# A change to a kernel

A Trainium2 kernel in raw Bass. Each change is traced through the code before it is run; then its result is given, and at the end why.

## The inputs

From the reference program:

~~~python
kernel_name = 'mk_xattn_seq_d4_seqx_r8_d3ba6f'
~~~

The reference program's inputs, by name, type and shape:

~~~text
x: float32 [32, 64, 256]
ctx_2048: float32 [32, 64, 256]
mask_1x1xSxS2_fc1: float32 [1, 1, 64, 64]
mask_Bx1xSxS2_ff1: float32 [32, 1, 64, 64]
mask_BxS2_bf1: bool [32, 64]
L0_xattn_ln1_s: float32 [256]
L0_xattn_ln1_b: float32 [256]
L0_xattn_w_qkv: float32 [256, 768]
L0_xattn_b_qkv: float32 [768]
L0_xattn_w_ao: float32 [256, 256]
L0_xattn_b_ao: float32 [256]
L0_xattn_ln2_s: float32 [256]
L0_xattn_ln2_b: float32 [256]
L0_xattn_w_q: float32 [256, 256]
L0_xattn_b_q: float32 [256]
L0_xattn_w_kv: float32 [256, 512]
L0_xattn_b_kv: float32 [512]
L0_xattn_w_co: float32 [256, 256]
L0_xattn_b_co: float32 [256]
L0_xattn_ln3_s: float32 [256]
L0_xattn_ln3_b: float32 [256]
L0_xattn_w1: float32 [256, 1024]
L0_xattn_b1: float32 [1024]
L0_xattn_w2: float32 [1024, 256]
L0_xattn_b2: float32 [256]
L1_xattn_ln1_w: float32 [256]
L1_xattn_ln1_b: float32 [256]
L1_xattn_ln2_w: float32 [256]
L1_xattn_ln2_b: float32 [256]
L1_xattn_maa_x: float32 [256]
L1_xattn_maa_w1: float32 [256, 160]
L1_xattn_maa_w2: float32 [5, 32, 256]
L1_xattn_maa_stack: float32 [1, 5, 256]
L1_xattn_time_decay: float32 [256]
L1_xattn_td_w1: float32 [256, 64]
L1_xattn_td_w2: float32 [64, 256]
L1_xattn_u: float32 [32, 8, 1]
L1_xattn_Wr: float32 [256, 256]
L1_xattn_Wk: float32 [256, 256]
L1_xattn_Wv: float32 [256, 256]
L1_xattn_Wg: float32 [256, 256]
L1_xattn_Wo: float32 [256, 256]
L1_xattn_gn_w: float32 [256]
L1_xattn_gn_b: float32 [256]
L1_xattn_ffn_maa_k: float32 [256]
L1_xattn_ffn_maa_r: float32 [256]
L1_xattn_Wfk: float32 [256, 256]
L1_xattn_Wfr: float32 [256, 256]
L1_xattn_Wfv: float32 [256, 256]
L2_xattn_ln1_scale: float32 [256]
L2_xattn_ln1_offset: float32 [256]
L2_xattn_wq1: float32 [256, 2048]
L2_xattn_bq1: float32 [2048]
L2_xattn_wk1: float32 [256, 2048]
L2_xattn_bk1: float32 [2048]
L2_xattn_wv1: float32 [256, 2048]
L2_xattn_bv1: float32 [2048]
L2_xattn_wo1: float32 [2048, 256]
L2_xattn_bo1: float32 [256]
L2_xattn_bias_k1: float32 [1, 1, 16, 128]
L2_xattn_bias_v1: float32 [1, 1, 16, 128]
L2_xattn_ln2_scale: float32 [256]
L2_xattn_ln2_offset: float32 [256]
L2_xattn_wq2: float32 [256, 2048]
L2_xattn_bq2: float32 [2048]
L2_xattn_wk2: float32 [256, 2048]
L2_xattn_bk2: float32 [2048]
L2_xattn_wv2: float32 [256, 2048]
L2_xattn_bv2: float32 [2048]
L2_xattn_wo2: float32 [2048, 256]
L2_xattn_bo2: float32 [256]
L2_xattn_bias_k2: float32 [1, 1, 16, 128]
L2_xattn_bias_v2: float32 [1, 1, 16, 128]
L2_xattn_ln_mlp_scale: float32 [256]
L2_xattn_ln_mlp_offset: float32 [256]
L2_xattn_w_fc1: float32 [256, 1024]
L2_xattn_b_fc1: float32 [1024]
L2_xattn_w_fc2: float32 [1024, 256]
L2_xattn_b_fc2: float32 [256]
L3_xattn_ln1_w: float32 [256]
L3_xattn_ln1_b: float32 [256]
L3_xattn_q_w: float32 [256, 256]
L3_xattn_q_b: float32 [256]
L3_xattn_k_w: float32 [256, 256]
L3_xattn_k_b: float32 [256]
L3_xattn_v_w: float32 [256, 256]
L3_xattn_v_b: float32 [256]
L3_xattn_cproj_w: float32 [256, 256]
L3_xattn_cproj_b: float32 [256]
L3_xattn_ln2_w: float32 [256]
L3_xattn_ln2_b: float32 [256]
L3_xattn_fc_w: float32 [256, 1024]
L3_xattn_fc_b: float32 [1024]
L3_xattn_proj_w: float32 [1024, 256]
L3_xattn_proj_b: float32 [256]
~~~

## The kernel

This version passes the check below. Parts that the changes do not touch are left out, as marked.

~~~python
import numpy as np
import concourse.bass as bass
from concourse import mybir
from contextlib import ExitStack
P = 128
D = 256
KT = D // P
NSEQ, SEQ = 32, 64
CHUNKS = 4
NB = NSEQ // CHUNKS
TOK = NB * SEQ
NT = TOK // P
HF = 4 * D
MT = HF // P
# ... lines 15 to 17 left out
H2 = 16
KX = SEQ + 1
# ... lines 20 to 25 left out
QK_OWN = [(0, True), (0, False), (1, True), (1, False)]
# ... lines 27 to 43 left out
NCOL = _at
ROWS = ["L0_bv_s", "L0_b_ao", "L0_bv_c", "L0_b_co", "L0_b2", "L2_bo1", "L2_bo2", "L2_bf2",
# ... lines 46 to 52 left out
NCONST = _at
WRES = [("L0_qkv", KT * 3 * D), ("L0_ao", KT * D), ("L0_q", KT * D), ("L0_kv", KT * 2 * D), ("L0_co", KT * D),
        ("L1_m1", KT * 160), ("L1_m2a", D), ("L1_m2b", D), ("L1_td1", KT * 64), ("L1_td2", D),
        ("L1_W", 8 * KT * D), ("L3_qkv", 3 * KT * D), ("L3_c", KT * D)]
WAT = {}
_at = 0
for _n, _w in WRES:
    WAT[_n] = (_at, _w)
    _at += _w
NWRES = _at
def build(nc, t_x, t_ctx, t_state, t_ltor, t_cross, t_bmask, t_cols, t_rows, t_consts, t_wres, t_mlp,
# ... lines 64 to 68 left out
    ctx = ExitStack()
    with ctx:
        def sb(name, cols, dt=f32):
            return ctx.enter_context(nc.sbuf_tensor(name, [P, cols], dt))[:, :]
        def view(ap, pat, **kw):
            return ap.rearrange(pat, **kw)
        cols = sb("cols", NCOL)
        rows = view(sb("rows", len(ROWS) * D), "p (r d) -> p r d", d=D)
        consts = sb("consts", NCONST)
        wres = sb("wres", NWRES)
        mlp_w = sb("mlp_w", KT * HF + MT * D)
        X = view(sb("X", NT * D), "p (t d) -> p t d", d=D)
        xn = view(sb("xn", NT * D), "p (t d) -> p t d", d=D)
        gn = xn.rearrange("p t d -> p (t d)").rearrange("p (c n) -> p c n", c=KT)
        ctxT = view(sb("ctxT", KT * TOK), "p (k n) -> p k n", k=KT)
        hT = view(sb("hT", KT * TOK), "p (k n) -> p k n", k=KT)
# ... lines 85 to 92 left out
        m_self = sb("m_self", SEQ)
        m_cross = view(sb("m_cross", NT * SEQ), "p (t k) -> p t k", t=NT)
        m_key8 = view(sb("m_key8", NT * SEQ, mybir.dt.uint8), "p (t k) -> p t k", t=NT)
# ... lines 96 to 99 left out
        s0 = view(sb("s0", KT * NB * S8), "p (k b j) -> p k b j", k=KT, b=NB)
        bst = view(sb("bst", NT * 6), "p (t s) -> p t s", t=NT)
        mv = view(sb("mv", NT * 2), "p (t s) -> p t s", t=NT)
        rstd = sb("rstd", NT)
# ... lines 104 to 112 left out
        def carve(layer, n):
            at = used.get(layer, 0)
            used[layer] = at + n
            assert used[layer] <= ARENA, (layer, used[layer])
            return arena[:, at:at + n]
        kbd = view(carve("att", KT * HG * TOK), "p (g h n) -> p g h n", g=KT, h=HG)
        T = view(carve("att", TR * TOK), "p (s h k) -> p s h k", s=TR, h=HG)
# ... lines 120 to 125 stand in the diff
        zA = carve("l1", TOK)
        zB = carve("l1", TOK)
        tw = carve("l1", TOK)
# ... lines 129 to 137 left out
        q2 = view(carve("l2", 2 * TOK), "p (s n) -> p s n", s=2)
# ... lines 139 to 142 left out
        c2T = view(carve("l2", H2 * TOK), "p (h n) -> p h n", h=H2)
        wo2 = view(carve("l2", H2 * D), "p (h d) -> p h d", h=H2)
        bank = [ctx.enter_context(nc.psum_tensor(f"bank{i}", [P, 512], f32)) for i in range(8)]
        RING = 6
        def col(name, k=0):
            return cols[:, COL[name] + k:COL[name] + k + 1]
        def row(name):
            return rows[:, ROWS.index(name), :]
# ... lines 151 to 156 left out
        ident = const("ident")
        sel = view(const("sel"), "p (j c) -> p j c", j=S8)
        hmask = const("headmask")
        w1 = view(mlp_w[:, 0:KT * HF], "p (k n) -> p k n", k=KT)
        w2 = view(mlp_w[:, KT * HF:], "p (m n) -> p m n", m=MT)
# ... lines 162 to 169 stand in the diff
            qk_mm qk_T kbd_dve kbd_pool v_mm v_bd att_scores att_scaled att_masked att_max att_sub att_exp
            att_tp att_PT att_pv att_out proj_mm
            mlp_up_mm mlp_act
# ... lines 173 to 175 left out
            l2_dbv l2_q_mm l2_q l2_k_mm l2_k l2_kb l2_v_mm l2_v l2_scores l2_max l2_sub l2_exp l2_prob_a
            l2_prob_b l2_rden l2_tp l2_PT l2_pv l2_c""".split()
        loop_sems = [sem(n) for n in names]
# ... lines 179 to 201 stand in the diff
                def take(pe, tag, stage, n):
                    i = ring["n"] % RING
                    ring["n"] += 1
                    if ring["freed"][i]:
                        pe.wait_ge(S[ring["freed"][i][0]], ring["freed"][i][1])
                    ring["freed"][i] = (stage, n)
                    ring["at"][tag] = i
                    return bank[i]
                def held(tag):
                    return bank[ring["at"][tag]]
# ... lines 212 to 227 stand in the diff
                            last = mm(b[0:rows_out, :], w[:, k, m0:m0 + rows_out], src[:, k, :],
                                      start=(k == 0), stop=(k == w.shape[1] - 1))
                        last.then_inc(S[signal], 1)
                    def out_proj(site, w, src, nk, before):
                        for t in range(NT):
                            before(t)
                            b = take(pe, ("proj", site, t), "x_updated", NT * site + t + 1)
                            for k in range(nk):
# ... lines 236 to 267 stand in the diff
                            if s < U:
                                g, t, n = s // NT, s % NT, U * a + s
                                if s == 0:
                                    pe.wait_ge(S["qk_T"], 4 * a + (2 if own else 3))
                                    pe.wait_ge(S["kbd_dve"], HG * (a + 1))
                                if s == NT:
                                    pe.wait_ge(S["qk_T"], 4 * a + 4)
                                    pe.wait_ge(S["kbd_pool"], HG * (a + 1))
# ... lines 276 to 282 stand in the diff
                                    last = mm(b[h * SEQ:(h + 1) * SEQ, :], qT[:, g, q0:q0 + SEQ], kbd[:, g, :, q0:q0 + SEQ],
                                              start=True, stop=True)
                                last.then_inc(S["att_scores"], 1)
                            if LAG <= s < U + LAG:
# ... lines 287 to 289 left out
                                for h in range(4):
                                    last = nc.tensor.transpose(b[:, h * P:(h + 1) * P],
                                                               T[:, n % TR, 2 * h:2 * h + 2, :].rearrange("p h k -> p (h k)"), ident)
                                last.then_inc(S["att_tp"], 1)
                            if s >= LAG + 1:
# ... lines 295 to 300 left out
                                for h in range(4):
                                    o = slice(32 * h, 32 * h + 32)
                                    for half in range(2):
                                        mm(b[o, half * SEQ:(half + 1) * SEQ], vbd[:, 2 * t + half, 4 * g + h, :],
                                           PTs[:, n % 2, h, half * SEQ:(half + 1) * SEQ], start=True, stop=True,
                                           tile_position=(0, 32 * h))
# ... lines 307 to 331 stand in the diff
                    m1 = weight("L1_m1")
                    pe.wait_ge(S["l1_xm0"], KT)
# ... lines 334 to 392 left out
                    for c in range(KT):
                        pe.wait_ge(S["l1_gn"], c + 1)
                        b = take(pe, ("gn", c), "l1_gn_T", c + 1)
                        for t in range(NT):
                            last = nc.tensor.transpose(b[:, t * P:(t + 1) * P], gn[:, c, t * P:(t + 1) * P], ident)
# ... lines 398 to 405 left out
                    for t in range(NT):
                        b = take(pe, ("rr", t), "l1_rr", t + 1)
                        for k in range(KT):
                            last = mm(b[:, 0:D], xm[:, 1, k, t * P:(t + 1) * P], l1w[:, 6, k, :], start=(k == 0), stop=(k == KT - 1))
                        last.then_inc(S["l1_rr_mm"], 1)
                    pe.wait_ge(S["l1_kk"], KT)
                    out_proj(4, l1w[:, 7], aT, KT, lambda t: None)
                    def cross2(z, L, site):
                        def head_w(n):
# ... lines 415 to 420 stand in the diff
                            w = head_w(n)
                            pe.wait_ge(S[f"w2_in{n % 3}"], 32 * (n // 3 + 1))
                            linear(("k2", n), w[:, 1], ctxT, 0, "l2_k_mm", "l2_k", n + 1)
                            b = take(pe, ("v2", n), "l2_v", n + 1)
                            for t in range(NT):
                                for k in range(KT):
                                    last = mm(b[:, t * P:(t + 1) * P], ctxT[:, k, t * P:(t + 1) * P], w[:, 2, k, :],
                                              start=(k == 0), stop=(k == KT - 1))
                            last.then_inc(S["l2_v_mm"], 1)
                        def scores(h):
                            n = H2 * z + h
                            pe.wait_ge(S["l2_q"], n + 1)
                            pe.wait_ge(S["l2_k"], n + 1)
                            pe.wait_ge(S["l2_kb"], n + 1)
                            b = take(pe, ("s2", n), "l2_sub", n + 1)
                            for t in range(NT):
                                for half in range(2):
                                    q0 = t * P + half * SEQ
                                    last = mm(b[half * SEQ:(half + 1) * SEQ, t * KX:(t + 1) * KX], q2[:, n % 2, q0:q0 + SEQ],
                                              k2[:, n % 2, 2 * t + half, :], start=True, stop=True)
                            last.then_inc(S["l2_scores"], 1)
                        def turn(h):
                            n = H2 * z + h
                            pe.wait_ge(S["l2_prob_a"], n + 1)
                            pe.wait_ge(S["l2_prob_b"], n + 1)
                            b = take(pe, ("tp2", n), "l2_PT", n + 1)
                            for t in range(NT):
                                last = nc.tensor.transpose(b[:, t * P:(t + 1) * P], pbd[:, n % 2, t, :], ident)
                            last.then_inc(S["l2_tp"], 1)
                        def weigh(h):
                            n = H2 * z + h
                            pe.wait_ge(S["l2_PT"], n + 1)
                            pe.wait_ge(S["l2_v"], n + 1)
                            b = take(pe, ("pv2", n), "l2_c", n + 1)
# ... lines 455 to 493 stand in the diff
                            if n == (0 if own else KT):
                                norm(L, ln_s, ln_b)
                            act.wait_ge(S["qk_mm"], 4 * a + n + 1)
                            out, b = (kT, bk) if key else (qT, bq)
                            A(out[:, m, :], held(("qk", a, n))[:, :], ACT.Identity, bias=col(b, m)).then_inc(S["qk_T"], 1)
# ... lines 499 to 510 left out
                    def mlp(m, bias, func):
# ... lines 512 to 535 left out
                    for c in range(KT):
                        act.wait_ge(S["l1_dec_mm"], c + 1)
                        A(dtmp[:, c, :], held(("dec", c))[:, :], ACT.Exp, bias=col("L1_time_decay", c)).then_inc(S["l1_dec"], 1)
                        act.wait_ge(S["l1_dec"], 2 * c + 1)
                        A(wdec[:, c, :].rearrange("p (b s) -> p b s", s=SLOT)[:, :, 1:SLOT],
                          dtmp[:, c, :].rearrange("p (b s) -> p b s", s=SEQ), ACT.Exp, scale=-1.0).then_inc(S["l1_dec"], 1)
# ... lines 542 to 548 stand in the diff
                        act.wait_ge(S["l1_var"], c + 1)
                        A(gn_sd, gn_var, ACT.Sqrt).then_inc(S["l1_sd"], 1)
# ... lines 551 to 568 left out
                    def cross2(z, L, bq, bk, ln_s, ln_b):
                        def query(h):
                            n = H2 * z + h
                            act.wait_ge(S["l2_q_mm"], n + 1)
                            if n >= 2:
                                act.wait_ge(S["l2_scores"], n - 1)
                            A(q2[:, n % 2, :], held(("q2", n))[:, :], ACT.Identity, bias=col(bq, h)).then_inc(S["l2_q"], 1)
                        def keys(h):
                            n = H2 * z + h
                            act.wait_ge(S["l2_k_mm"], n + 1)
                            if n == 0:
                                act.wait_ge(S["x_updated"], 5 * NT)
                            if n >= 2:
                                act.wait_ge(S["l2_scores"], n - 1)
                            A(k2[:, n % 2, :, 0:SEQ], held(("k2", n))[:, :].rearrange("p (b k) -> p b k", b=NB), ACT.Identity,
                              bias=col(bk, h)).then_inc(S["l2_k"], 1)
# ... lines 585 to 597 stand in the diff
                            A(PT2[:, n % 2].rearrange("p t q -> p (t q)"), held(("tp2", n))[:, :], ACT.Copy).then_inc(S["l2_PT"], 1)
                    cross2(0, 5, "L2_bq1", "L2_bk1", "L2_ln1_s", "L2_ln1_b")
# ... lines 600 to 606 left out
                def _(dve):
                    V = nc.vector
                    steps = [0]
                    def settle(ins):
                        steps[0] += 1
# ... lines 612 to 617 stand in the diff
                                dve.wait_ge(S["proj_mm"], NT * site + t + 1)
                                y = held(("proj", site, t))[:, 0:D]
# ... lines 620 to 624 left out
                                if biased is not None:
                                    dve.wait_ge(S["x_biased"], biased + 1)
                                V.tensor_tensor(X[:, t, :], X[:, t, :], y, ALU.add).then_inc(S["x_updated"], 1)
                            if 1 <= s <= NT and L is not None:
# ... lines 629 to 641 stand in the diff
                        for h in range(HG):
                            V.tensor_scalar(kbd[:, 0, h, :], kT[:, 0, :], hmask[:, h:h + 1], None, ALU.mult).then_inc(S["kbd_dve"], 1)
                        def values():
                            for g in range(NT // 2):
                                dve.wait_ge(S["v_mm"], 2 * a + g + 1)
                                for half in range(2):
                                    for par in range(2):
                                        src = held(("v", a, g))[half * SEQ:(half + 1) * SEQ, :].rearrange(
                                            "p (t h r d) -> p t h r d", t=2, h=8, r=2)[:, :, :, par, :]
                                        brow = row(bv)[half * SEQ:(half + 1) * SEQ, :].rearrange(
                                            "p (h r d) -> p h r d", h=8, r=2)[:, :, par, :].unsqueeze(1).to_broadcast([SEQ, 2, 8, 16])
                                        dst = vbd[par * SEQ:(par + 1) * SEQ, 4 * g + half:4 * g + half + 3:2, :, par * 16:(par + 1) * 16]
                                        V.tensor_tensor(dst, src, brow, ALU.add).then_inc(S["v_bd"], 1)
# ... lines 655 to 657 left out
                        for s in range(U + LAG + 1):
# ... lines 659 to 674 left out
                            if s >= LAG + 1:
# ... lines 676 to 678 left out
                                b = held(("pv", n))
                                settle(V.reciprocal(rden[:, n % 2, :], b[:, P:2 * P]))
# ... lines 681 to 687 stand in the diff
                    attention(1, "L0_bv_c", lambda t: m_cross[:, t, :])
# ... lines 689 to 695 stand in the diff
                        V.tensor_tensor(o[:, :, 1:SEQ], h[:, :, 0:SEQ - 1], h[:, :, 1:SEQ], ALU.subtract)
                        settle(V.tensor_tensor(o[:, :, 0:1], st, h[:, :, 0:1], ALU.subtract))
                    dve.wait_ge(S["ctxT_ready"], KT)
                    shift(3, 1)
# ... lines 700 to 706 stand in the diff
                        for c in range(KT):
                            dve.wait_ge(S["l1_y_mm"], KT * i + c + 1)
# ... lines 709 to 762 left out
                    for c in range(KT):
                        dve.wait_ge(S["l1_gn_T"], c + 1)
                        dve.wait_ge(S["l1_rkvg"], 4 * KT)
                        V.tensor_tensor(aT[:, c, :], dtmp[:, c, :], gateT[:, c, :], ALU.mult).then_inc(S["l1_gated"], 1)
                    renew(3, None, 4)
                    shift(4, 0)
                    for k, name in enumerate(("L1_fmk", "L1_fmr")):
# ... lines 770 to 776 stand in the diff
                        dve.wait_ge(S["l1_relu"], c + 1)
                        V.tensor_tensor(aT[:, c, :], dtmp[:, c, :], dtmp[:, c, :], ALU.mult).then_inc(S["l1_kk"], 1)
                    renew(4, None, 5, gate=True)
                    def cross2(z, biv):
                        def value(h):
                            n = H2 * z + h
                            dve.wait_ge(S["l2_v_mm"], n + 1)
# ... lines 784 to 828 left out
                def _(pool):
                    G = nc.gpsimd
                    steps = [0]
                    def settle(ins):
                        steps[0] += 1
                        ins.then_inc(S["pool_step"], 1)
                        pool.wait_ge(S["pool_step"], steps[0])
                    def power(out, var, n, signal):
                        settle(G.tensor_scalar(out, var, 1.0, EPS, ALU.mult, ALU.add))
                        G.tensor_tensor(out, out, neghalf.to_broadcast([P, n]), ALU.pow).then_inc(S[signal], 1)
                    def norm(L):
                        for t in range(NT):
                            pool.wait_ge(S["ln_mv"], NT * L + t + 1)
                            if L:
                                pool.wait_ge(S["ln_xn"], NT * (L - 1) + t + 1)
# ... lines 844 to 850 stand in the diff
                        pool.wait_ge(S["qk_T"], 4 * a + (3 if a == 0 else 2))
                        for h in range(HG):
                            G.tensor_scalar(kbd[:, 1, h, :], kT[:, 1, :], hmask[:, h:h + 1], 1.0, ALU.mult, ALU.mult).then_inc(S["kbd_pool"], 1)
                        U = KT * NT
                        for s in range(U + 1):
# ... lines 856 to 860 left out
                            if s >= 1:
                                n = U * a + s - 1
                                pool.wait_ge(S["att_max"], n + 1)
                                G.tensor_tensor(T[:, n % TR], T[:, n % TR], nmax[:, n % TR, :].unsqueeze(2).to_broadcast([P, HG, SEQ]), ALU.add)\
                                    .then_inc(S["att_sub"], 1)
                    pool.wait_ge(s_small, SMALL)
# ... lines 867 to 873 stand in the diff
                    G.tensor_scalar(a_key, m_key, -1.0, NEG_BIG, ALU.add, ALU.mult).then_inc(S["masks_ready"], 1)
                    pool.wait_ge(S["masks_ready"], 3)
# ... lines 876 to 879 left out
                    norm(2)
                    bias(2, "L0_b2")
# ... lines 882 to 888 stand in the diff
                            G.tensor_tensor(o[:, :, 1:SEQ], h[:, :, 0:SEQ - 1], h[:, :, 1:SEQ], ALU.subtract).then_inc(S[signal], 1)
                            G.tensor_tensor(o[:, :, 0:1], st, h[:, :, 0:1], ALU.subtract).then_inc(S[signal], 1)
                    pool.wait_ge(S["ctxT_ready"], KT)
                    pool.wait_ge(S["x_updated"], 3 * NT)
                    G.memset(wdec.rearrange("p k (b s) -> p (k b) s", s=SLOT)[:, :, 0:1], 0.0).then_inc(S["slots_zero"], 1)
# ... lines 894 to 942 left out
                    attention(2, lambda t: a_key[:, t, :])
                    norm(9)
# ... lines 945 to 963 stand in the diff
                            .then_inc(S[f"w2_in{n % 3}"], 16)
                    for n in range(3):
                        head_weights(n)
                    sp.wait_ge(S["x_updated"], 3 * NT)
                    sp.dma_start(mlp_w, t_mlp[1]).then_inc(S["mlp_in"], 16)
                    sp.wait_ge(S["x_updated"], 5 * NT)
                    sp.dma_start(flat(wo2), t_wo2[0]).then_inc(S["wo_in"], 16)
                    for n in range(3, 2 * H2):
                        if n == H2 + 3:
                            sp.wait_ge(S["x_updated"], 6 * NT)
                            sp.dma_start(flat(wo2), t_wo2[1]).then_inc(S["wo_in"], 16)
# ... lines 975 to 983 stand in the diff
    p = np.arange(P)
    sel = np.zeros((P, S8, P), np.float32)
# ... lines 986 to 995 left out
    return np.concatenate([parts[n].astype(np.float32) for n, _ in CONSTS], axis=1)
def kernel(**inputs):
# ... lines 998 to 1037 left out
    cols = np.concatenate([vec[n].reshape(-1, P).T for n in COL2 + COL8 + COL16], axis=1)
    rows = np.concatenate([vec[n].reshape(-1) for n in ROWS])
    m2 = L(1, "maa_w2")
    wres = {
# ... lines 1042 to 1050 left out
    wres = np.concatenate([wres[n] for n, _ in WRES], axis=1)
    mlp = np.stack([np.concatenate([rows_on_partitions(a), rows_on_partitions(b)], axis=1) for a, b in
                    ((L(0, "w1"), L(0, "w2")), (L(2, "w_fc1"), L(2, "w_fc2")), (L(3, "fc_w"), L(3, "proj_w")))])
    w2, b2, wo2 = [], [], []
# ... lines 1055 to 1059 left out
    arrays = {
        "x_in": tokens(x), "ctx_in": tokens(enc), "state": st,
        "ltor": g("mask_1x1xSxS2_fc1").reshape(SEQ, SEQ), "cross": tokens(g("mask_Bx1xSxS2_ff1").reshape(NSEQ, SEQ, SEQ)),
        "bmask": g("mask_BxS2_bf1").view(np.uint8).reshape(CHUNKS, NT, 2, SEQ).transpose(0, 2, 1, 3).reshape(CHUNKS, 2, NT * SEQ),
# ... lines 1064 to 1069 stand in the diff
    out = nc.dram_tensor("out_0", (CHUNKS, P, NT * D), mybir.dt.float32, kind="ExternalOutput").ap()
    build(nc, *args, out)
    r = run(nc, [{f"in_{k}": v for k, v in arrays.items()}], core_ids=[0]).results[0]["out_0"]
    return r.reshape(CHUNKS, P, NT, D).transpose(0, 2, 1, 3).reshape(NSEQ, SEQ, D)
~~~

## The check

Each version is built for the chip and then run in the instruction-level simulator with its race detector on. The run must end, and the outputs must be finite and agree with the reference within bounds. A version can fail by a data race, a semaphore race, a deadlock, NaN or inf, wrong values, a read of memory that it has not written, or a refusal by the build. The simulator fills memory that was never written with NaN and refuses most reads of bytes that still belong to an earlier tile. The race detector takes semaphore waits and drains, with what follows from them, as order. Queue order serves between TensorE's matmuls and transposes, except in the row-tile case below; on another engine it does not order a compute instruction's write after an earlier compute instruction's read, whatever the distance. It also counts as data races, when nothing orders them, two engines on one PSUM bank and 32-partition quadrant, reads included; two matmuls from different row tiles of one tiling mode into one bank and quadrant; and two Pool instructions in which different Q7 cores both read or both write the same 16 partitions, the cores being counted from each operand's start partition. A wait on an engine's compute instruction covers its earlier compute instructions. Most reads of SBUF or PSUM bytes last written under another tensor's name are refused, padding included.

## Change 1, to the kernel above

~~~diff
--- before.py
+++ after.py
@@ -120,6 +120,7 @@
         PTs = view(carve("att", 2 * TOK), "p (s h q) -> p s h q", s=2, h=4)
         rden = view(carve("att", 2 * P), "p (s q) -> p s q", s=2)
         ctx_tok = view(carve("att", NT * D), "p (t d) -> p t d", t=NT)
+        x_first = view(carve("att", NT * D), "p (t d) -> p t d", t=NT)
         gT = view(carve("mlp", MT * TOK), "p (m n) -> p m n", m=MT)
         sxT = view(carve("l1", KT * TOK), "p (k n) -> p k n", k=KT)
         xm = view(carve("l1", 2 * KT * TOK), "p (s k n) -> p s k n", s=2, k=KT)
@@ -162,8 +163,9 @@
         l1w = view(weight("L1_W", 1)[:, 0, :], "p (w k n) -> p w k n", w=8, k=KT)
         def sem(name):
             return ctx.enter_context(nc.semaphore(name))
-        s_small, s_wl0, s_wl1, s_wl3, s_once = map(sem, ("vectors_in", "w_l0_in", "w_l1_in", "w_l3_in", "preset"))
-        names = """x_in ctx_in state_in mask_in mlp_in wo_in w2_in0 w2_in1 w2_in2 out_done
+        s_small, s_qkv, s_wl0, s_wl1, s_wl3, s_once, s_ctx0, s_chunk0 = map(
+            sem, ("vectors_in", "w_qkv_in", "w_l0_in", "w_l1_in", "w_l3_in", "preset", "ctx0_in", "chunk0_in"))
+        names = """next_in mlp_in wo_in w2_in0 w2_in1 w2_in2 out_done
             masks_ready slots_zero ctx_tp ctxT_ready
             dve_step pool_step act_step
             ln_mv ln_rstd ln_xn ln_tp ln_hT x_biased x_updated
@@ -179,23 +181,42 @@
         S = dict(zip(names, loop_sems))
         nums = [s.num for s in loop_sems]
         assert nums == list(range(nums[0], nums[0] + len(nums)))
+        def flat(ap):
+            return ap.rearrange("p a b -> p (a b)")
+        def load_chunk(queue, c, first, rest):
+            queue.dma_start(flat(ctx_tok), c(t_ctx)).then_inc(first, 16)
+            queue.dma_start(flat(x_first), c(t_x)).then_inc(rest, 16)
+            queue.dma_start(flat(m_cross), c(t_cross)).then_inc(rest, 16)
+            for half in range(2):
+                queue.dma_start(flat(m_key8[half * SEQ:(half + 1) * SEQ]),
+                                c(t_bmask)[half, :].partition_broadcast(SEQ)).then_inc(rest, 16)
+            queue.dma_start(s0.rearrange("p k b j -> p (k b j)"), c(t_state)).then_inc(rest, 16)
+        def load_weights(queue, s, first, last):
+            a, b = WAT[first][0], WAT[last][0] + WAT[last][1]
+            queue.dma_start(wres[:, a:b], t_wres[:, a:b]).then_inc(s, 16)
         with nc.Block() as block:
             @block.sync
             def _(sp):
-                sp.dma_start(consts, t_consts).then_inc(s_small, 16)
-                sp.dma_start(cols, t_cols).then_inc(s_small, 16)
-                sp.dma_start(m_self[0:SEQ, :], t_ltor).then_inc(s_small, 16)
-                sp.dma_start(m_self[SEQ:P, :], t_ltor).then_inc(s_small, 16)
-                sp.dma_start(rows.rearrange("p r d -> p (r d)"), t_rows.partition_broadcast(P)).then_inc(s_small, 16)
-                for s, first, last in ((s_wl0, "L0_qkv", "L0_co"), (s_wl1, "L1_m1", "L1_W"), (s_wl3, "L3_qkv", "L3_c")):
-                    a, b = WAT[first][0], WAT[last][0] + WAT[last][1]
-                    sp.dma_start(wres[:, a:b], t_wres[:, a:b]).then_inc(s, 16)
+                sp.dma_start(consts[:, 0:P], t_consts[:, 0:P]).then_inc(s_small, 16)
+                load_chunk(sp, lambda t: t[0], s_ctx0, s_chunk0)
+                load_weights(sp, s_wl1, "L1_m1", "L1_W")
+            @block.scalar
+            def _(act):
+                act.dma_start(cols, t_cols).then_inc(s_small, 16)
+                load_weights(act, s_qkv, "L0_qkv", "L0_qkv")
+                act.dma_start(m_self[0:SEQ, :], t_ltor).then_inc(s_small, 16)
+                act.dma_start(m_self[SEQ:P, :], t_ltor).then_inc(s_small, 16)
+                act.dma_start(consts[:, P:], t_consts[:, P:]).then_inc(s_small, 16)
+                act.dma_start(rows.rearrange("p r d -> p (r d)"), t_rows.partition_broadcast(P)).then_inc(s_small, 16)
+                load_weights(act, s_wl0, "L0_ao", "L0_co")
+                load_weights(act, s_wl3, "L3_qkv", "L3_c")
             @block.gpsimd
             def _(pool):
                 nc.gpsimd.memset(neghalf, -0.5).then_inc(s_once, 1)
                 nc.gpsimd.memset(vbd, 0.0).then_inc(s_once, 1)
                 nc.gpsimd.memset(pbd, 0.0).then_inc(s_once, 1)
-        SMALL, ONCE = 5 * 16, 3
+        SMALL, ONCE = 6 * 16, 3
+        CHUNK0 = 5 * 16
         with nc.Fori(0, CHUNKS) as chunk:
             with nc.Block() as block:
                 ring = {"n": 0, "freed": [None] * RING, "at": {}}
@@ -212,16 +233,46 @@
                 @block.tensor
                 def _(pe):
                     mm = nc.tensor.matmul
-                    def transposes(tag, src, need, tp, used_by, n_used):
-                        b = [take(pe, (tag, k), used_by, n_used + k + 1) for k in range(KT)]
+                    def transposes():
+                        b = [take(pe, ("ctx", k), "ctxT_ready", k + 1) for k in range(KT)]
                         for t in range(NT):
-                            need(t)
                             for k in range(KT):
-                                last = nc.tensor.transpose(b[k][:, t * P:(t + 1) * P], src[:, t, k * P:(k + 1) * P], ident)
+                                last = nc.tensor.transpose(b[k][:, t * P:(t + 1) * P], ctx_tok[:, t, k * P:(k + 1) * P], ident)
                                 if t == NT - 1:
-                                    last.then_inc(S[tp], 1)
-                    def norm(L):
-                        transposes(("ln", L), xn, lambda t: pe.wait_ge(S["ln_xn"], NT * L + t + 1), "ln_tp", "ln_hT", KT * L)
+                                    last.then_inc(S["ctx_tp"], 1)
+                    def norm(L, before_last=None):
+                        b = [take(pe, ("ln", L, half), "ln_hT", 2 * KT * L + KT * (half + 1)) for half in range(2)]
+                        for t in range(NT):
+                            if t == NT - 1 and before_last:
+                                before_last()
+                            pe.wait_ge(S["ln_xn"], NT * L + t + 1)
+                            for k in range(KT):
+                                o = k * TOK // 2 + t % 2 * P
+                                last = nc.tensor.transpose(b[t // 2][:, o:o + P], xn[:, t, k * P:(k + 1) * P], ident)
+                                if t % 2:
+                                    last.then_inc(S["ln_tp"], 1)
+                    def norm_and_linears(L, jobs):
+                        banks = {}
+                        def half(job, part):
+                            tag, w, m0, signal, used_by, n = job
+                            if part == 0:
+                                banks[tag] = take(pe, tag, used_by, n)
+                            h = slice(part * TOK // 2, (part + 1) * TOK // 2)
+                            for k in range(KT):
+                                last = mm(banks[tag][:, h], w[:, k, m0:m0 + P], hT[:, k, h], start=(k == 0), stop=(k == KT - 1))
+                            if part:
+                                last.then_inc(S[signal], 1)
+                        early = len(jobs) // 2
+                        def before_last():
+                            pe.wait_ge(S["ln_hT"], 2 * KT * L + KT)
+                            for job in jobs[:early]:
+                                half(job, 0)
+                        norm(L, before_last)
+                        for job in jobs[early:]:
+                            half(job, 0)
+                        pe.wait_ge(S["ln_hT"], 2 * KT * (L + 1))
+                        for job in jobs:
+                            half(job, 1)
                     def linear(tag, w, src, m0, signal, used_by, n, rows_out=P):
                         b = take(pe, tag, used_by, n)
                         for k in range(w.shape[1]):
@@ -236,32 +287,28 @@
                                 last = mm(b[:, 0:D], src[:, k, t * P:(t + 1) * P], w[:, k, :],
                                           start=(k == 0), stop=(k == nk - 1))
                             last.then_inc(S["proj_mm"], 1)
-                    def values(a, wv, kv_src):
-                        for g in range(NT // 2):
-                            b = take(pe, ("v", a, g), "v_bd", 8 * a + 4 * (g + 1))
-                            for i in range(2):
-                                t = 2 * g + i
-                                for k in range(KT):
-                                    last = mm(b[:, i * D:(i + 1) * D], kv_src[:, k, t * P:(t + 1) * P], wv[:, k, :],
-                                              start=(k == 0), stop=(k == KT - 1))
-                            last.then_inc(S["v_mm"], 1)
+                    def values(a, wv, kv_src, g):
+                        b = take(pe, ("v", a, g), "v_bd", 8 * a + 4 * (g + 1))
+                        for i in range(2):
+                            t = 2 * g + i
+                            for k in range(KT):
+                                last = mm(b[:, i * D:(i + 1) * D], kv_src[:, k, t * P:(t + 1) * P], wv[:, k, :],
+                                          start=(k == 0), stop=(k == KT - 1))
+                        last.then_inc(S["v_mm"], 1)
                     def attention(a, L, site, wq, wk, wv, kv_src, w_out):
                         def project(m, key, n):
                             w, src = (wk, kv_src) if key else (wq, hT)
                             linear(("qk", a, n), w, src, m * P, "qk_mm", "qk_T", 4 * a + n + 1)
                         own = kv_src is hT
                         if own:
-                            norm(L)
-                            pe.wait_ge(S["ln_hT"], KT * (L + 1))
-                            project(0, True, 0)
-                            project(0, False, 1)
-                            project(1, True, 2)
+                            norm_and_linears(L, [(("qk", a, n), wk if key else wq, m * P, "qk_mm", "qk_T", 4 * a + n + 1)
+                                                 for n, (m, key) in enumerate(QK_OWN[:3])])
                         else:
                             project(0, True, 0)
                             project(1, True, 1)
-                            norm(L)
-                            values(a, wv, kv_src)
-                            pe.wait_ge(S["ln_hT"], KT * (L + 1))
+                            norm(L, lambda: values(a, wv, kv_src, 0))
+                            values(a, wv, kv_src, 1)
+                            pe.wait_ge(S["ln_hT"], 2 * KT * (L + 1))
                             project(0, False, 2)
                         U = KT * NT
                         for s in range(U + LAG + 1):
@@ -276,7 +323,8 @@
                                 if s == 2:
                                     project(1, False, 3)
                                     if own:
-                                        values(a, wv, kv_src)
+                                        for i in range(NT // 2):
+                                            values(a, wv, kv_src, i)
                                 b = take(pe, ("s", n), "att_scaled", n + 1)
                                 for h in range(2):
                                     q0 = t * P + h * SEQ
@@ -307,25 +355,28 @@
                                     last = mm(b[o, P:2 * P], const("ones2"), PTs[:, n % 2, h, :], start=True, stop=True,
                                               tile_position=(0, 32 * h))
                                 last.then_inc(S["att_pv"], 1)
+                        if a == 0:
+                            pe.wait_ge(s_wl0, 16)
                         out_proj(site, w_out, aT, KT, lambda t: pe.wait_ge(S["att_out"], U * a + NT + t + 1))
                     def mlp(m, L, site):
                         pe.wait_ge(S["mlp_in"], 16 * (m + 1))
-                        pe.wait_ge(S["ln_hT"], KT * (L + 1))
-                        for i in range(MT):
+                        norm_and_linears(L, [(("mlp", m, i), w1, i * P, "mlp_up_mm", "mlp_act", MT * m + i + 1)
+                                             for i in range(4)])
+                        for i in range(4, MT):
                             linear(("mlp", m, i), w1, hT, i * P, "mlp_up_mm", "mlp_act", MT * m + i + 1)
                         pe.wait_ge(S["mlp_act"], MT * (m + 1))
                         out_proj(site, w2, gT, MT, lambda t: None)
                     pe.wait_ge(s_small, SMALL)
-                    pe.wait_ge(S["ctx_in"], 16)
-                    transposes("ctx", ctx_tok, lambda t: None, "ctx_tp", "ctxT_ready", 0)
-                    pe.wait_ge(s_wl0, 16)
+                    pe.wait_ge(s_ctx0, 16)
+                    transposes()
+                    pe.wait_ge(s_qkv, 16)
                     pe.wait_ge(s_once, ONCE)
                     qkv = weight("L0_qkv")
                     attention(0, 0, 0, qkv[:, :, 0:D], qkv[:, :, D:2 * D], qkv[:, :, 2 * D:3 * D], hT, weight("L0_ao"))
                     pe.wait_ge(S["ctxT_ready"], KT)
+                    pe.wait_ge(s_wl0, 16)
                     kv = weight("L0_kv")
                     attention(1, 1, 1, weight("L0_q"), kv[:, :, 0:D], kv[:, :, D:2 * D], ctxT, weight("L0_co"))
-                    norm(2)
                     mlp(0, 2, 2)
                     norm(3)
                     pe.wait_ge(s_wl1, 16)
@@ -415,6 +466,7 @@
                             return w2ring[:, n % 3, :].rearrange("p (w k d) -> p w k d", w=3, k=KT)
                         def query(h):
                             n = H2 * z + h
+                            pe.wait_ge(S[f"w2_in{n % 3}"], 32 * (n // 3 + 1))
                             linear(("q2", n), head_w(n)[:, 0], hT, 0, "l2_q_mm", "l2_q", n + 1)
                         def keys_values(h):
                             n = H2 * z + h
@@ -455,39 +507,58 @@
                             for t in range(NT):
                                 last = mm(b[:, t * P:(t + 1) * P], v2[:, n % 2, t, :], PT2[:, n % 2, t, :], start=True, stop=True)
                             last.then_inc(S["l2_pv"], 1)
+                        def project(t, heads):
+                            if heads[0] == 0:
+                                take(pe, ("proj", site, t), "x_updated", NT * site + t + 1)
+                            b = held(("proj", site, t))
+                            for h in heads:
+                                last = mm(b[:, 0:D], c2T[:, h, t * P:(t + 1) * P], wo2[:, h, :],
+                                          start=(h == 0), stop=(h == H2 - 1), skip_group_check=True)
+                            if heads[-1] == H2 - 1:
+                                last.then_inc(S["proj_mm"], 1)
                         keys_values(0)
-                        norm(L)
-                        pe.wait_ge(S["ln_hT"], KT * (L + 1))
-                        query(0)
-                        for h in range(H2):
+                        pe.wait_ge(S[f"w2_in{(H2 * z + 1) % 3}"], 32 * ((H2 * z + 1) // 3 + 1))
+                        norm_and_linears(L, [(("q2", H2 * z + h), head_w(H2 * z + h)[:, 0], 0, "l2_q_mm", "l2_q", H2 * z + h + 1)
+                                             for h in range(2)])
+                        for h in range(H2 - 1):
                             scores(h)
-                            if h + 1 < H2:
-                                keys_values(h + 1)
+                            if h >= 1:
+                                query(h + 1)
+                            keys_values(h + 1)
                             if h >= 1:
                                 weigh(h - 1)
-                            if h + 1 < H2:
-                                query(h + 1)
                             turn(h)
+                        early, late = range(H2 - 2), range(H2 - 2, H2)
+                        scores(H2 - 1)
+                        weigh(H2 - 2)
+                        pe.wait_ge(S["wo_in"], 16 * (z + 1))
+                        pe.wait_ge(S["l2_c"], H2 * z + len(early))
+                        project(0, early)
+                        turn(H2 - 1)
+                        project(1, early)
                         weigh(H2 - 1)
-                        pe.wait_ge(S["wo_in"], 16 * (z + 1))
+                        project(2, early)
                         pe.wait_ge(S["l2_c"], H2 * (z + 1))
-                        out_proj(site, wo2, c2T, H2, lambda t: None)
+                        for t in range(NT - 1):
+                            project(t, late)
+                        project(NT - 1, range(H2))
                     cross2(0, 5, 5)
                     cross2(1, 6, 6)
-                    norm(7)
                     mlp(1, 7, 7)
                     pe.wait_ge(s_wl3, 16)
                     w3 = weight("L3_qkv", 1)[:, 0, :].rearrange("p (w k n) -> p w k n", w=3, k=KT)
                     attention(2, 8, 8, w3[:, 0], w3[:, 1], w3[:, 2], ctxT, weight("L3_c"))
-                    norm(9)
                     mlp(2, 9, 9)
                 @block.scalar
                 def _(act):
                     A = nc.scalar.activation
                     def norm(L, s, b):
-                        for k in range(KT):
-                            act.wait_ge(S["ln_tp"], KT * L + k + 1)
-                            A(hT[:, k, :], held((("ln", L), k))[:, :], ACT.Identity, bias=col(b, k), scale=col(s, k)).then_inc(S["ln_hT"], 1)
+                        for half in range(2):
+                            h = slice(half * TOK // 2, (half + 1) * TOK // 2)
+                            for k in range(KT):
+                                act.wait_ge(S["ln_tp"], 2 * KT * L + KT * (half + 1))
+                                A(hT[:, k, h], held(("ln", L, half))[:, k * TOK // 2:(k + 1) * TOK // 2],
+                                  ACT.Identity, bias=col(b, k), scale=col(s, k)).then_inc(S["ln_hT"], 1)
                     def attention(a, L, bq, bk, ln_s, ln_b):
                         own = a == 0
                         for n, (m, key) in enumerate(QK_OWN if own else QK_ENC):
@@ -542,7 +613,7 @@
                     rkvg(2, vT, ACT.Copy)
                     rkvg(3, qT, ACT.Copy)
                     rkvg(4, gateT, ACT.Silu)
-                    act.wait_ge(S["state_in"], 16)
+                    act.wait_ge(s_chunk0, CHUNK0)
                     def gn_roots(c):
                         act.wait_ge(S["l1_cent"], c + 1)
                         A(gnsq, gn[:, c, :], ACT.Square).then_inc(S["l1_sq"], 1)
@@ -585,13 +656,15 @@
                         keys(0)
                         norm(L, ln_s, ln_b)
                         query(0)
+                        query(1)
                         for h in range(H2):
                             n = H2 * z + h
                             act.wait_ge(S["l2_sub"], n + 1)
                             A(E2[:, n % 2], E2[:, n % 2], ACT.Exp, scale=float(P) ** -0.5).then_inc(S["l2_exp"], 1)
                             if h + 1 < H2:
+                                if h >= 1:
+                                    query(h + 1)
                                 keys(h + 1)
-                                query(h + 1)
                             act.wait_ge(S["l2_tp"], n + 1)
                             if n >= 2:
                                 act.wait_ge(S["l2_pv"], n - 1)
@@ -612,6 +685,7 @@
                         ins.then_inc(S["dve_step"], 1)
                         dve.wait_ge(S["dve_step"], steps[0])
                     def renew(site, biased, L, gate=False):
+                        src = x_first if site is None else X
                         for s in range(NT + 2):
                             if s < NT and site is not None:
                                 t = s
@@ -629,13 +703,13 @@
                                 t = s - 1
                                 if site is not None:
                                     dve.wait_ge(S["x_updated"], NT * site + t + 1)
-                                settle(V.bn_stats(bst[:, t, :], X[:, t, :]))
+                                settle(V.bn_stats(bst[:, t, :], src[:, t, :]))
                                 V.bn_aggr(mv[:, t, :], bst[:, t, :]).then_inc(S["ln_mv"], 1)
                             if s >= 2 and L is not None:
                                 t = s - 2
                                 dve.wait_ge(S["ln_mv"], NT * L + t + 1)
                                 dve.wait_ge(S["ln_rstd"], NT * L + t + 1)
-                                V.tensor_scalar(xn[:, t, :], X[:, t, :], mv[:, t, 0:1], rstd[:, t:t + 1], ALU.subtract, ALU.mult)\
+                                V.tensor_scalar(xn[:, t, :], src[:, t, :], mv[:, t, 0:1], rstd[:, t:t + 1], ALU.subtract, ALU.mult)\
                                     .then_inc(S["ln_xn"], 1)
                     def attention(a, bv, mult):
                         dve.wait_ge(S["qk_T"], 4 * a + 1)
@@ -681,7 +755,7 @@
                                 V.tensor_tensor(aT[:, g, t * P:(t + 1) * P], b[:, 0:P], rden[:, n % 2, :], ALU.mult).then_inc(S["att_out"], 1)
                     dve.wait_ge(s_small, SMALL)
                     dve.wait_ge(s_once, ONCE)
-                    dve.wait_ge(S["x_in"], 16)
+                    dve.wait_ge(s_chunk0, CHUNK0)
                     renew(None, None, 0)
                     attention(0, "L0_bv_s", lambda t: m_self)
                     renew(0, 0, 1)
@@ -689,7 +763,7 @@
                     renew(1, 1, 2)
                     renew(2, 2, 3)
                     def shift(L, state_row):
-                        dve.wait_ge(S["ln_hT"], KT * L + 1)
+                        dve.wait_ge(S["ln_hT"], 2 * KT * L + KT + 1)
                         h = hT[:, 0, :].rearrange("p (b s) -> p b s", s=SEQ)
                         o = sxT[:, 0, :].rearrange("p (b s) -> p b s", s=SEQ)
                         st = ctxT[:, 0, :].rearrange("p (b s) -> p b s", s=SEQ)[:, :, state_row:state_row + 1]
@@ -700,7 +774,7 @@
                     for c in range(KT):
                         if c:
                             dve.wait_ge(S["l1_sx"], 2)
-                        dve.wait_ge(S["ln_hT"], 3 * KT + c + 1)
+                        dve.wait_ge(S["ln_hT"], 7 * KT + c + 1)
                         V.scalar_tensor_tensor(xm[:, 1, c, :], sxT[:, c, :], col("L1_maa_x", c), hT[:, c, :], ALU.mult, ALU.add)\
                             .then_inc(S["l1_xm0"], 1)
                     for i, f in enumerate(FS):
@@ -770,7 +844,7 @@
                         for c in range(KT):
                             if c:
                                 dve.wait_ge(S["l1_sx2"], 2)
-                            dve.wait_ge(S["ln_hT"], 4 * KT + c + 1)
+                            dve.wait_ge(S["ln_hT"], 9 * KT + c + 1)
                             V.scalar_tensor_tensor(xm[:, k, c, :], sxT[:, c, :], col(name, c), hT[:, c, :], ALU.mult, ALU.add)\
                                 .then_inc(S["l1_x2"], 1)
                     for c in range(KT):
@@ -844,7 +918,7 @@
                             power(rstd[:, t:t + 1], mv[:, t, 1:2], 1, "ln_rstd")
                     def bias(L, name):
                         pool.wait_ge(S["ln_xn"], NT * (L + 1))
-                        G.tensor_tensor(X, X, row(name).unsqueeze(1).to_broadcast([P, NT, D]), ALU.add).then_inc(S["x_biased"], 1)
+                        G.tensor_tensor(X, x_first if L == 0 else X, row(name).unsqueeze(1).to_broadcast([P, NT, D]), ALU.add).then_inc(S["x_biased"], 1)
                     def attention(a, add):
                         if a == 2:
                             pool.wait_ge(S["x_updated"], 8 * NT)
@@ -867,7 +941,7 @@
                     pool.wait_ge(s_once, ONCE)
                     norm(0)
                     bias(0, "L0_b_ao")
-                    pool.wait_ge(S["mask_in"], 3 * 16)
+                    pool.wait_ge(s_chunk0, CHUNK0)
                     G.tensor_scalar(a_self, m_self, 10000.0, -10000.0, ALU.mult, ALU.add).then_inc(S["masks_ready"], 1)
                     G.tensor_scalar(a_cross, m_cross, 10000.0, -10000.0, ALU.mult, ALU.add).then_inc(S["masks_ready"], 1)
                     settle(G.tensor_copy(m_key, m_key8))
@@ -882,7 +956,7 @@
                     norm(3)
                     def shift(L, state_row, signal):
                         for c in range(1, KT):
-                            pool.wait_ge(S["ln_hT"], KT * L + c + 1)
+                            pool.wait_ge(S["ln_hT"], 2 * KT * L + KT + c + 1)
                             h = hT[:, c, :].rearrange("p (b s) -> p b s", s=SEQ)
                             o = sxT[:, c, :].rearrange("p (b s) -> p b s", s=SEQ)
                             st = ctxT[:, c, :].rearrange("p (b s) -> p b s", s=SEQ)[:, :, state_row:state_row + 1]
@@ -945,19 +1019,11 @@
                     bias(9, "L3_pb")
                 @block.sync
                 def _(sp):
-                    def flat(ap):
-                        return ap.rearrange("p a b -> p (a b)")
-                    sp.dma_start(flat(X), t_x[chunk]).then_inc(S["x_in"], 16)
-                    sp.dma_start(flat(ctx_tok), t_ctx[chunk]).then_inc(S["ctx_in"], 16)
-                    sp.dma_start(flat(m_cross), t_cross[chunk]).then_inc(S["mask_in"], 16)
-                    for half in range(2):
-                        sp.dma_start(flat(m_key8[half * SEQ:(half + 1) * SEQ]),
-                                     t_bmask[chunk, half, :].partition_broadcast(SEQ)).then_inc(S["mask_in"], 16)
-                    sp.dma_start(s0.rearrange("p k b j -> p (k b j)"), t_state[chunk]).then_inc(S["state_in"], 16)
                     sp.dma_start(mlp_w, t_mlp[0]).then_inc(S["mlp_in"], 16)
                     def head_weights(n):
                         if n >= 3:
                             sp.wait_ge(S["l2_q_mm"], n - 2)
+                            sp.wait_ge(S["l2_v_mm"], n - 2)
                             sp.wait_ge(S["l2_dbv"], n - 2)
                         sp.dma_start(w2ring[:, n % 3, :], t_w2[n]).then_inc(S[f"w2_in{n % 3}"], 16)
                         sp.dma_start(b2ring[:, n % 3].rearrange("p w d -> p (w d)"), t_b2[n].partition_broadcast(P))\
@@ -975,9 +1041,12 @@
                         head_weights(n)
                     sp.wait_ge(S["x_updated"], 8 * NT)
                     sp.dma_start(mlp_w, t_mlp[2]).then_inc(S["mlp_in"], 16)
-                    sp.wait_ge(S["x_updated"], 10 * NT)
-                    sp.dma_start(t_out[chunk], flat(X)).then_inc(S["out_done"], 16)
-                    sp.wait_ge(S["out_done"], 16)
+                    load_chunk(sp, lambda t: t[1:CHUNKS + 1][chunk], S["next_in"], S["next_in"])
+                    sp.wait_ge(S["next_in"], 16 + CHUNK0)
+                    for t in range(NT):
+                        sp.wait_ge(S["x_updated"], 9 * NT + t + 1)
+                        sp.dma_start(t_out[chunk][:, t * D:(t + 1) * D], X[:, t, :]).then_inc(S["out_done"], 16)
+                    sp.wait_ge(S["out_done"], 16 * NT)
             nc.gpsimd.sem_clear(range(nums[0], nums[0] + len(nums)))
             nc.all_engine_barrier()
 def shape_constants():
@@ -1064,6 +1133,8 @@
         "cols": cols, "rows": rows, "consts": shape_constants(), "wres": wres, "mlp": mlp,
         "w2": np.concatenate(w2), "b2": np.concatenate(b2), "wo2": np.stack(wo2),
     }
+    for k in ("x_in", "ctx_in", "state", "cross", "bmask"):
+        arrays[k] = np.concatenate([arrays[k], arrays[k][:1]])
     arrays = {k: np.ascontiguousarray(v) for k, v in arrays.items()}
     nc = bacc.Bacc("TRN2", target_bir_lowering=False, num_devices=1)
     args = [nc.dram_tensor(f"in_{k}", v.shape, mybir.dt.from_np(v.dtype), kind="ExternalInput").ap() for k, v in arrays.items()]
~~~

### Trace

1. Hunks in order.
- Carve `x_first` (NT*D = 1024 columns) in arena layer "att".
- Semaphores: `x_in ctx_in state_in mask_in` go; `next_in`, `s_qkv`, `s_ctx0`, `s_chunk0` come.
- Preamble: chunk 0 loads, `consts[:, 0:P]` and the L1 weights on SP, the other constants and weights on ACT, SMALL 96, CHUNK0 80.
- PE: `norm` uses one bank per token half; `norm_and_linears` splits linears by half; `values` takes g; `s_wl0` waits move.
- `cross2`: queries 0 and 1 early, `project` accumulates wo2 over early heads.
- ACT: norm by halves, query order. DVE and Pool: `src`, `ln_hT` constants, bias source.
- SP: next chunk prefetched at `8 * NT`, output stored per t. Host: five arrays get a fifth row.

2. Preamble counts. s_small: SP 1 (`consts[:, 0:P]`), ACT 5 (cols, two m_self, rest of consts, rows), so 6*16 = 96. s_chunk0: x, cross, two bmask, state = 80. s_ctx0 16. Every wait on them asks for the full sum, so two queues on s_small cannot satisfy one early. Weight columns: L0_qkv under s_qkv, L0_ao to L0_co under s_wl0. The first ao read is out_proj of attention 0, after `if a == 0: pe.wait_ge(s_wl0, 16)`; q/kv/co follow another such wait.

3. Does a later chunk read stale inputs, since s_chunk0 is never cleared? The data come from `load_chunk(... next_in, next_in)`: six DMAs, 96, and SP waits `16 + CHUNK0` = 96 before the end barrier. For chunk 3, `t[1:5][3]` is row 4, which the concatenation supplies. `next_in` is in names and is cleared after completion.

4. Does the prefetch overwrite live bytes? It starts at x_updated >= 32, when sites 0 to 7 are finished. m_cross was read by attention 1, m_key8 by the copy into m_key near the start of the chunk, s0 in layer 1. The arena is shared: attention 2 uses kbd, T, PTs and rden, carved before ctx_tok; mlp(2) writes gT, 8*512 = 4096 columns from 0, while kbd alone spans 2*8*512 = 8192. So x_first and ctx_tok lie beyond gT. Layers l1 and l2 do overlap them, but finished by site 6; c2T and wo2 reads precede proj_mm, hence x_updated.

5. X is no longer loaded. First write: `G.tensor_tensor(X, x_first if L == 0 else X, ...)`, after ln_xn NT, which DVE raises after waiting s_chunk0. First read of X: renew(0, 0, 1) after x_biased 1. renew(None) reads `src = x_first`. The previous chunk's stores of X end under `out_done, 16 * NT` = 64 before the barrier. Each store waits 36+t+1, the update of that t; disjoint columns afterwards.

6. Does x_first fit? ARENA and TR are left out. att is 8192 + 512*TR + 1024 + 256 + 1024 + 1024 = 11520 + 512*TR. l2, under the same assert, holds at least 1024 + 8192 + 4096 plus k2 (1040), and v2, PT2, E2, pbd are not placed by printed lines. A modest TR fits; this cannot be closed fully.

7. norm by hand, L=0: t=0,1 go to half 0 at columns k*256 + (t%2)*128; t=1 raises ln_tp to 2; t=2,3 go to the second bank, ln_tp 4. ACT waits 2 then 4, reads k*256:(k+1)*256 into hT[:, k, h]. That places tokens correctly. ln_hT becomes 1..4: (h0,k0),(h0,k1),(h1,k0),(h1,k1). Row k is complete at KT+k+1. DVE: shift(3) 12+3 = 15; xm 7*KT+c+1 = 15,16; L=4 9*KT+c+1 = 19,20. Pool c=1: 2KT L+4. All agree.

8. hT half 0 is now overwritten before t=3 is normalized. Who may still read it? PE reads precede its own transposes, which ACT waits for; DVE reads precede its ln_xn; Pool shift reads are behind l1_sx/l1_sx2, which DVE consumes, and Pool's adds into xm are behind l1_xm, which PE waits for. Ordered.

9. PSUM in `half`: part 0 runs both k with start and stop, then part 1 starts again in the same bank. The Trainium skill's PSUM page says start clears bits, not data, over the bank; part 0 is already complete, so its sums stay. ACT reads only after part 1's increment. The ln banks differ from these, so ACT never meets PE in one bank.

10. Ring deadlock, attention 0: ctx 0,1; ln 2,3; jobs 4,5,0. The third waits ctxT_ready 1 before the first two complete. Its producer is left out; in the printed ACT q/k loop no such copy stands and DVE starts attention on qk_T, while the old third projection already needed it, so it must come before that loop. mlp: ring is proj i..i+3, ln i+4,i+5, jobs i..i+3 waiting x_updated of t=0..3; the two early ones need t=0,1 only, which DVE gives without PE. attention 1: values 0 takes i+2, needing x_updated 3, also independent.

11. cross2 ring, z=0: k2 i+4, v2 i+5, ln i,i+1, q2(0) i+2, q2(1) i+3, s(0) i+4, k(1) i+5, v(1) i, tp(0) i+1; h=1: s i+2, q(2) i+3, k(2) i+4 (l2_sub 1), v(2) i+5 (l2_k 2), pv(0) i (l2_v 2), tp(1) i+1. ACT issues exp(0), keys(1), PT(0), exp(1), query(2), keys(2): each finds its matmul already issued. Middle trips reuse each role's own bank.

12. Tail: s(15) A, pv(14) B (l2_q 16), p0 C (l2_k 16), tp(15) D (l2_v 16), p1 E (l2_c 14), pv(15) F (l2_PT 15), p2 A (l2_sub 16), p3 B (l2_c 15). project(0, early) waits l2_c 14; weigh(13) was issued in trip 14 and scores(15) before it. DVE's order is left out, but head 13's result cannot need turn(15) sensibly. Each proj bank is exclusive until x_updated; start only at h=0, stop at 15, so partial sums survive interruptions in other banks. t=3 does all 16 heads at once.

13. Weight ring: query(h+1) now precedes keys_values(h+1), so q_mm alone would free a slot too soon; `sp.wait_ge(S["l2_v_mm"], n - 2)` closes that. Head 17: slot 2, wait 32*6 = 192; its load needs q_mm and v_mm 15, both past. Head 19's load waits x_updated 24, needed only at h=2 of z=1. q2: ACT query(n) waits scores n-1; query(17) asks 16, available after z=0.

14. PE waits mlp_in before norm: the loads were queued on SP at x_updated 0, 12, 32, all reachable. No cycle.

15. Weighing: no fault in the printed lines. The riskiest access is the prefetch into ctx_tok/x_first, closed by the 8*NT wait and by gT ending at 4096. Residual doubt is the hidden arena size, DVE order in cross2, and hidden ln_hT waits. The forecast is a pass.

Verdict before the run: it passes the check (chance of passing: 79 in 100).

### Result

The version passed the check.

## Why change 1 passed

A near version failed with a data race:

~~~text
PsumBankConflict: PSUM bank conflict (core 0): PE WRITE(bank2) and the earlier Activation READ(bank2) both use PSUM bank 2, partitions 0-31, and nothing orders them: the earlier instruction is Activation instruction #11 and engine PE is only synchronized with Activation instructions through #8.
Prior Instruction I-2956 : ACT Activation wait:S[ln_tp]>=1 out=[dt.float32@hT_set:[[1024, 128], [1, 256]]] in=[dt.float32@bank2_set:[[512, 128], [1, 256]], dt.float32@cols_set+2:[[228, 128], [1, 1]], dt.float32@cols_set:[[228, 128], [1, 1]], 0] func=ActivationFunctionType.Identity  update:S[ln_hT]++1
[cut]
~~~

From that version to this one:

~~~diff
--- before.py
+++ after.py
@@ -242,5 +242,5 @@
                                     last.then_inc(S["ctx_tp"], 1)
                     def norm(L, before_last=None):
-                        b = [take(pe, ("ln", L, k), "ln_hT", 2 * KT * L + KT + k + 1) for k in range(KT)]
+                        b = [take(pe, ("ln", L, half), "ln_hT", 2 * KT * L + KT * (half + 1)) for half in range(2)]
                         for t in range(NT):
                             if t == NT - 1 and before_last:
@@ -248,5 +248,6 @@
                             pe.wait_ge(S["ln_xn"], NT * L + t + 1)
                             for k in range(KT):
-                                last = nc.tensor.transpose(b[k][:, t * P:(t + 1) * P], xn[:, t, k * P:(k + 1) * P], ident)
+                                o = k * TOK // 2 + t % 2 * P
+                                last = nc.tensor.transpose(b[t // 2][:, o:o + P], xn[:, t, k * P:(k + 1) * P], ident)
                                 if t % 2:
                                     last.then_inc(S["ln_tp"], 1)
@@ -556,6 +557,7 @@
                             h = slice(half * TOK // 2, (half + 1) * TOK // 2)
                             for k in range(KT):
-                                act.wait_ge(S["ln_tp"], 2 * KT * L + KT * half + k + 1)
-                                A(hT[:, k, h], held(("ln", L, k))[:, h], ACT.Identity, bias=col(b, k), scale=col(s, k)).then_inc(S["ln_hT"], 1)
+                                act.wait_ge(S["ln_tp"], 2 * KT * L + KT * (half + 1))
+                                A(hT[:, k, h], held(("ln", L, half))[:, k * TOK // 2:(k + 1) * TOK // 2],
+                                  ACT.Identity, bias=col(b, k), scale=col(s, k)).then_inc(S["ln_hT"], 1)
                     def attention(a, L, bq, bk, ln_s, ln_b):
                         own = a == 0
@@ -1021,4 +1023,5 @@
                     def head_weights(n):
                         if n >= 3:
+                            sp.wait_ge(S["l2_q_mm"], n - 2)
                             sp.wait_ge(S["l2_v_mm"], n - 2)
                             sp.wait_ge(S["l2_dbv"], n - 2)
~~~

The easiest place to break is `norm`, where ACT now drains the first two token tiles while PE is still transposing the last two. In layer 0 the ring gives `ctx` banks 0 and 1 and `ln` banks 2 and 3. The passing version writes `b[t // 2]`: t=0,1 fill bank 2 and t=2,3 fill bank 3. ACT waits for `ln_tp` 2, which covers both k blocks of the first half, and reads bank 2 while PE writes only bank 3. The next user of bank 2 waits in `take` for `ln_hT` 2.

The near version took one bank per k and wrote `b[k][:, t * P:(t + 1) * P]`. ACT, released at `ln_tp>=1`, read 256 columns of bank 2 while PE went on to t=2 in the same bank, having waited only for `ln_xn`. The message names this bank, an ACT read into `hT` and an unordered PE write; the write is the t=2 transpose, since in layer 0 `before_last` waits for `ln_hT` 2 ahead of t=3 and the next user of the bank waits in `take`. Disjoint columns do not help. The rule is in the check's text and in the Trainium skill's PSUM page: two engines on one bank and quadrant must be ordered, whichever columns they touch. The near version on a chip is not run.

The trace in hindsight. The forecast was right. Step 7 decided it with "t=2,3 go to the second bank", though only as a fact about token placement. Step 9 compared the `ln` banks with those of the linears; no step asked whether ACT's read of half 0 meets PE's transposes of half 1, and step 15 named the prefetch as the riskiest access. Step 10 is false for mlp(1): by step 12's own tail the last takes before it are p0 C, tp(15) D, p1 E, pv(15) F, p2 A and p3 B, so the `ln` halves take C and D and the jobs E, F, A and B, and the second early job waits for `l2_c`, not for `x_updated`. That does no harm, because these waits need nothing that PE issues later. Steps 6, 10 and 12 rested on left-out lines: `ARENA` and `TR`, the producer of `ctxT_ready`, and DVE's order in `cross2`. Step 4 placed the `s0` reads in layer 1 without printed lines. The pass settles the space, and the ring order and the prefetch for the simulator only.

To carry over. When a PSUM consumer on another engine is moved up to start on part of a result, check that the producer's remaining writes go to a different bank or quadrant or are ordered after that read, since disjoint columns of one bank and quadrant still conflict when nothing orders them.
